# A change to a kernel

A Trainium2 kernel in raw Bass. Each change is traced through the code before it is run; then its result is given, and at the end why.

## The inputs

From the reference program:

~~~python
kernel_name = 'mk_early_fusion_d1_tok_img1024_r4_a06761'
~~~

The reference program's inputs, by name, type and shape:

~~~text
x: float32 [16, 3, 96, 96]
txt: float32 [16, 77, 256]
L0_tok_ln1_g: float32 [768]
L0_tok_ln1_b: float32 [768]
L0_tok_W_proj: float32 [768, 256]
L0_tok_b_proj: float32 [256]
L0_tok_ln2_g: float32 [256]
L0_tok_ln2_b: float32 [256]
L0_tok_cls_token: float32 [1, 1, 256]
L0_tok_pos_emb: float32 [1, 37, 256]
L0_attn_w_attn: float32 [768, 256]
L0_attn_w_proj: float32 [256, 256]
L0_ffn_gate_w: float32 [256, 8]
L0_ffn_w1: float32 [8, 256, 1024]
L0_ffn_b1: float32 [8, 1024]
L0_ffn_w2: float32 [8, 1024, 256]
L0_ffn_b2: float32 [8, 256]
~~~

## The kernel

This version passes the check below. Parts that the changes do not touch are left out, as marked.

~~~python
from contextlib import ExitStack
import concourse.bass as bass
from concourse import mybir
ALU = mybir.AluOpType
ACT = mybir.ActivationFunctionType
AX = mybir.AxisListType
F32 = mybir.dt.float32
BF16 = mybir.dt.bfloat16
F32R = mybir.dt.float32r
I32 = mybir.dt.int32
U32 = mybir.dt.uint32
LN_EPS = 1e-5
# ... lines 13 to 20 left out
def fusion_program(nc, x, txt, ln1_g, ln1_b, w_patch, b_patch, ln2_g, ln2_b, cls_token, pos_emb,
                   w_attn, w_proj, gate_w, w1, b1, w2, b2, out):
    B, C, HH, _ = x.shape
    S, E = txt.shape[1:]
    PS = 16
    G = HH // PS
    T = 1 + G * G + S
    R = B * G
    PD = C * PS * PS
    PC = PD // 128
# ... lines 31 to 51 left out
    HALF = B // 2
    TILES = G
    WP = G // 2
    PROJ, LOGITS = EC * T, 2 * EC * T
    RANKS = EC * T
    TELLS = RANKS + (SECOND + 1) * X
# ... lines 58 to 64 stand in the diff
            return ctx.enter_context(nc.sbuf_tensor(name, shape, dt))
        def sem(name):
            return ctx.enter_context(nc.semaphore(name))
        experts = sb("experts", [128, X, FC * E])
        w2_sb = experts[:, :, :].rearrange("p e (c d) -> p e c d", c=FC)
        w1_ring = sb("w1_ring", [128, RING, EC * F])
        w1_now = w1_ring[:, :, :].rearrange("p s (k f) -> p s k f", k=EC)
        rows_room = sb("rows_room", [128, B * E])
        rows = rows_room[0:T, 0:B * E].rearrange("p (b n) -> p b n", b=B)
# ... lines 74 to 83 left out
        px = carve(C * PS * HH).rearrange("p (c n) -> p c n", c=C)[0:R]
        pxT = carve(PC * G * R).rearrange("p (c u a v r) -> p c u a v r", c=PC, u=WP, a=2, v=2)
        w_patch_sb = carve(PC * E).rearrange("p (c e) -> p c e", c=PC)
        w_nat = carve(4 * EC * E).rearrange("p (n e) -> p n e", n=4 * EC)
        b1_nat = carve(128)[0:X * FC]
        pz = carve(TILES * E).rearrange("p (s n) -> p s n", s=TILES)[0:R]
        b_patch_bc = carve(E)[0:R]
        ln2_g_bc = carve(E)[0:R]
        ln2_b_bc = carve(E)[0:R]
        pos_bc = carve(WP * E).rearrange("p (w n) -> p w n", w=WP)[0:R]
        carve = carver(w1_ring[:, :, :].rearrange("p s n -> p (s n)"))
        cls_pos = carve(2 * E).rearrange("p (s n) -> p s n", s=2)[0:1]
        ln_rows = carve(PD // 2)[0:4]
        pxn = carve(4 * PD).rearrange("p (s n) -> p s n", s=4)[0:R]
# ... lines 98 to 134 left out
        before = sb("before", [T, T], BF16)
# ... lines 136 to 141 left out
        pg = sb("pg", [128, C, 2, PC // C])
        px_six = sb("px_six", [R, G, C, 6])
        pz_six = sb("pz_six", [R, G, 6])
        pmv = sb("pmv", [R, G, 2])
        prs = sb("prs", [R, G, 2])
        zmv = sb("zmv", [R, G, 2])
        zrs = sb("zrs", [R, G, 2])
# ... lines 149 to 198 left out
        bank = [ctx.enter_context(nc.psum_tensor(f"bank{i}", [128, 512], F32)) for i in range(8)]
# ... lines 200 to 203 left out
        pg_ready = sem("pg_ready")
        ld_z = sem("ld_z")
        ld_const = sem("ld_const")
        ld_nat = sem("ld_nat")
        ld_cls = sem("ld_cls")
        ld_txt = sem("ld_txt")
# ... lines 210 to 216 stand in the diff
        st_out = [sem("st_out0"), sem("st_out1")]
        pool_const = sem("pool_const")
        pool_chain = sem("pool_chain")
        cls_done = sem("cls_done")
        v_zero = sem("v_zero")
        v_ones = sem("v_ones")
# ... lines 223 to 227 left out
        px_Tcopied = sem("px_Tcopied")
# ... lines 229 to 232 left out
        pz_biased = sem("pz_biased")
        pz_scaled = sem("pz_scaled")
        pz_done = sem("pz_done")
# ... lines 236 to 248 left out
        xnT_copied = sem("xnT_copied")
# ... lines 250 to 298 left out
        act_split = sem("act_split")
        gelu_done = sem("gelu_done")
        y_ps = sem("y_ps")
        y_biased = sem("y_biased")
        blk_done = sem("blk_done")
        LN1_EARLY, PEELED = 3, 4
# ... lines 305 to 311 stand in the diff
                step(s, s % 2)
            with eng.Fori(2, B // 2 - 1) as i:
                step(2 * i, 0)
# ... lines 315 to 320 stand in the diff
            return n if not isinstance(n, int) or 0 <= n < B else None
        def early(index, least):
            return isinstance(index, int) and index < least
        block = ctx.enter_context(nc.Block())
        @block.sync
        def _(sp):
            xv = x.rearrange("b c (h p) w -> c b h (p w)", p=PS)
            for c in range(C):
                sp.dma_start(px[:, c, :], xv[c]).then_inc(ld_x[c], 16)
# ... lines 330 to 340 stand in the diff
            sp.dma_start(w_nat[:, 3 * EC:, :], w_proj.rearrange("(m p) e -> p m e", p=128)).then_inc(ld_nat, 16)
            sp.dma_start(cls_pos[:, 0, :], cls_token[0]).then_inc(ld_cls, 16)
            sp.dma_start(cls_pos[:, 1, :], pos_emb[0, 0:1, :]).then_inc(ld_cls, 16)
# ... lines 344 to 368 stand in the diff
            for e in range(X):
                sp.dma_start(w2_sb[:, e], w2[e].rearrange("(c p) d -> p c d", p=128)).then_inc(ld_w2[e], 16)
            def keep(b, par):
                sp.wait_ge(x2n_ready, b + 1)
                sp.dma_start(token_rows[bass.ds(b * T, T), :], x2[:, par, :]).then_inc(st_x2[par], 16)
            def load_w1(k):
                e = sp.value_load(blk_ex[0:1, k:k + 1], min_val=0, max_val=X - 1)
                if k >= RING:
                    sp.wait_ge(hid_ps, 2 * (k - RING + 1))
                sp.dma_start(w1_now[:, k % RING], w1[bass.ds(e, 1)].rearrange("e (k p) f -> p (e k) f", p=128))\
                    .then_inc(ld_w1[k % RING], 16)
            loop_by(2, sp, B - 2, keep)
            sp.wait_ge(blk_ex_done, 1)
# ... lines 382 to 385 left out
            sp.wait_ge(ld_blk[1], 16)
            sp.wait_ge(pv_ps, B)
            load_w1(2)
            sp.wait_ge(proj_ps, B)
            sp.dma_start(b2_bc, b2.partition_broadcast(128)).then_inc(ld_b2, 16)
            load_w1(3)
            sp.wait_ge(blk_ex_done, 2)
# ... lines 393 to 395 left out
        def _(pool):
# ... lines 397 to 435 left out
            def rstd(mv, rs, chain, base):
                n, m, _ = mv.shape
                pool.tensor_tensor(rs[:, :, 1], mv[:, :, 1], eps[0:n, 0:m], ALU.add).then_inc(chain, 1)
# ... lines 439 to 443 left out
            def tile_rstd(t):
                pool.wait_ge(pz_stats, t + 1)
                rstd(zmv[:, t:t + 1, :], zrs[:, t:t + 1, :], pz_pool, t).then_inc(pz_rstd, 1)
            def add_ln2_b(u):
                pool.tensor_tensor(pos_bc[:, u, :], pos_bc[:, u, :], ln2_b_bc, ALU.add).then_inc(posb_done, 1)
            for w in range(G):
                patch_rstd(w)
            pool.wait_ge(v_zero, 2)
            for v in range(2):
                ins = pool.memset(ones_pair[:, v, v * DK:(v + 1) * DK], 1.0)
# ... lines 454 to 464 stand in the diff
                pool.wait_ge(ln1_stats, n + 1)
                rstd(mv1[:, g, :], rs1[:, g, :], ln1_pool, 2 * n).then_inc(ln1_pool, 1)
                pool.wait_ge(ln1_pool, 2 * n + 2)
            def normalise(n, par):
                pool.tensor_tensor(xn[:, par, :], rows[:, n, :],
                                   mv1[:, n, 0:1].to_broadcast([T, E]), ALU.subtract).then_inc(xn_scaled, 1)
                pool.wait_ge(xn_scaled, n - 1)
                pool.tensor_tensor(xn[:, par, :], xn[:, par, :],
# ... lines 473 to 481 stand in the diff
                if k >= RING:
                    pool.wait_ge(blk_done, k - RING + 1)
                known = B if k >= EARLY else FIRST
                pool.indirect_dma_start(
                    out=blk_in[:, k % RING, :], out_offset=None, in_=token_rows[0:known * T, :],
# ... lines 487 to 491 left out
                    out=out_rows, out_offset=bass.IndirectOffsetOnAxis(ap=to_row[:, k:k + 1].bitcast(U32), axis=0),
                    in_=blk_out[:, k % 2, :], in_offset=None,
                    bounds_check=last_row, oob_is_err=False).then_inc(st_out[k % 2], 16)
            def attention(s, par):
                ahead, b = entry(s + 2), entry(s - 1)
# ... lines 497 to 502 stand in the diff
                    for image in range(2):
                        pool.wait_ge(st_x2[image], 16 * ((FIRST + 1 - image) // 2))
                    pool.wait_ge(from_row_done, 1)
                    load_block(0)
                    load_block(1)
# ... lines 508 to 528 left out
        def _(act):
            for n, vec in enumerate((ln1_g, ln1_b)):
                act.dma_start(ln_rows[2 * n:2 * n + 2, :], vec.rearrange("(u n) -> u n", u=PC // C)).then_inc(ld_ln, 16)
# ... lines 532 to 534 left out
            for u in range(PC // C):
                act.dma_start(w_patch_sb.rearrange("k (c u) e -> k u c e", c=C)[:, u],
                              w_patch.rearrange("(u k c) e -> u k c e", u=PC // C, c=C)[u]).then_inc(ld_patch, 16)
            act.wait_ge(pg_ready, 1)
            def patch_evict(w):
                first = patch_bank(w)
# ... lines 541 to 547 stand in the diff
            for w in range(G - 1):
                patch_evict(w)
            def keep_wT(g):
                act.wait_ge(wT_ps, g + 1)
                dst = w_attnT[:, :, g * 256:(g + 1) * 256] if g < 3 else w_projT[:, :, :]
                act.activation(dst, bank[6 + g % 2][:, :].rearrange("p (k n) -> p k n", k=EC), ACT.Copy)\
# ... lines 554 to 557 left out
            act.activation(b1T[:, :], bank[6][:, 0:X * FC], ACT.Copy).then_inc(wT_copied, 1)
            act.wait_ge(v_ones, 1)
            act.wait_ge(pairs_known, 1)
            A, V, OX = bank[0], bank[1], bank[7]
            def copy_xnT(n, par):
                act.wait_ge(xnT_ps, n + 1)
                if not early(n, 2):
                    act.wait_ge(v_ps, n - 1)
                act.activation(xnT[:, par, :, :], V[:, E:E + EC * T].rearrange("p (k t) -> p k t", k=EC),
                               ACT.Copy).then_inc(xnT_copied, 1)
            def copy_q(n):
                act.wait_ge(qk_ps, n + 1)
                if not early(n, 1):
# ... lines 571 to 576 left out
            def copy_v(n, par, more=True):
# ... lines 578 to 580 left out
                if not early(n, 2):
                    act.wait_ge(pv_ps, n - 1)
                act.activation(v_pad[:, par, :, 0:4:3, :],
                               V[0:T, 0:E].rearrange("p (g v d) -> p g v d", g=H // 2, v=2), ACT.Copy)\
                   .then_inc(v_copied, 1)
            copy_xnT(0, 0)
# ... lines 587 to 594 stand in the diff
                    act.wait_ge(logit_ps, r)
                act.activation(x2T[:, :, :], OX[:, 0:EC * T].rearrange("p (k t) -> p k t", k=EC),
                               ACT.Copy).then_inc(x2T_copied, 1)
            def keep_ranks():
                act.wait_ge(early_ranks_ps, 1)
                act.activation(count1[:, :], A[0:T, FIRST * X:(FIRST + 1) * X], ACT.Copy).then_inc(ranks_kept, 1)
# ... lines 601 to 605 left out
            def attention(s, par):
                f, n, m, r = entry(s), entry(s + 1), entry(s + 2), entry(s - 2)
                def copy_pT(g, copied=pT_copied):
                    act.wait_ge(pT_ps, NG * f + g + 1)
                    if g == 0 and not early(f, 1):
                        act.wait_ge(pv_ps, f)
                    act.activation(probsT[:, g, :, :, :],
                                   bank[2 + g][0:T, 0:HG * T].rearrange("p (c v t) -> p c v t", c=EC, v=2),
# ... lines 614 to 638 left out
                if m is not None:
                    copy_xnT(m, par)
# ... lines 641 to 648 left out
            def expert(k, par, split=True):
                e = act.value_load(blk_ex[0:1, bass.ds(k, 1)], min_val=0, max_val=X - 1)
                for c in range(FC):
                    if c % 4 == 0:
                        act.wait_ge(hid_ps, 2 * k + c // 4 + 1)
                        if not early(k, 2):
                            act.wait_ge(y_ps, k - 1)
                    ins = act.activation(actT[:, par, c, :],
                                         bank[2 * par + c // 4][:, c % 4 * 128:(c % 4 + 1) * 128],
# ... lines 658 to 678 left out
        def _(pe):
            pe.wait_ge(pool_const, 7)
            def keep_awake(times):
                for n in range(times):
                    pe.matmul(bank[6][0:T, 0:HG * T], ident_bf[:, :], mask_bf[:, :, :].rearrange("p h t -> p (h t)"),
                              start=True, stop=True)
            def patch_T(w):
                first = patch_bank(w)
                pe.wait_ge(px_norm, w + 1)
                if 2 <= w < G - 1:
                    pe.wait_ge(px_Tcopied, w - 1)
                for c in range(PC):
                    ins = pe.transpose(bank[first + c // 3][:, (c % 3) * R:(c % 3 + 1) * R],
                                       pxn[:, w % 4, c * 128:(c + 1) * 128], ident[0:R, 0:R])
                ins.then_inc(px_T, 1)
            def patch_mm(t, passes=range(PC)):
                a, u = t // WP, t % WP
# ... lines 696 to 705 stand in the diff
                    ins.then_inc(pz_ps, 1)
            def weight_T(g):
                if g == 0:
                    pe.wait_ge(ld_nat, 32)
                if g >= 2:
                    pe.wait_ge(wT_copied, g - 1)
                for k in range(EC):
                    for i in range(2):
                        ins = pe.transpose(bank[6 + g % 2][:, k * 256 + i * 128:k * 256 + (i + 1) * 128],
# ... lines 715 to 717 left out
            for c in range(C):
                ins = pe.transpose(bank[7][:, 4 * c:4 * c + 4], ln_rows.rearrange("r (k c) -> r c k", c=C)[:, c, :],
# ... lines 720 to 729 left out
            patch_mm(0, range(0, PC // 2))
            patch_T(3)
            patch_mm(0, range(PC // 2, PC))
# ... lines 733 to 735 left out
            patch_mm(1)
            patch_mm(2)
            weight_T(0)
            patch_mm(3)
            weight_T(1)
            patch_mm(4)
            weight_T(2)
            weight_T(3)
# ... lines 744 to 750 stand in the diff
                pe.wait_ge(xn_ready, n + 1)
                for k in range(EC):
                    ins = pe.transpose(V[:, E + k * T:E + (k + 1) * T], xn[:, par, k * 128:(k + 1) * 128],
                                       ident[0:T, 0:T])
                ins.then_inc(xnT_ps, 1)
            def project_qk(n, par):
                pe.wait_ge(xnT_copied, n + 1)
                for m in range(2 * EC):
                    for k in range(EC):
                        ins = pe.matmul(A[:, m * T:(m + 1) * T], w_attnT[:, k, m * 128:(m + 1) * 128],
                                        xnT[:, par, k, :], start=(k == 0), stop=(k == EC - 1))
                ins.then_inc(qk_ps, 1)
            def project_v(n, par):
                for k in range(EC):
                    ins = pe.matmul(V[0:T, 0:E], xnT[:, par, k, :], w_attnT[:, k, 2 * E:3 * E],
                                    start=(k == 0), stop=(k == EC - 1))
                ins.then_inc(v_ps, 1)
            def mask(g):
                pe.matmul(bank[2 + g][0:T, 0:HG * T], ident_bf[:, :],
# ... lines 770 to 795 left out
                                       ident[0:T, 0:T])
                ins.then_inc(x2T_ps, 1)
            def find_logits(r):
                pe.wait_ge(x2T_copied, r + 1)
                for k in range(EC):
                    ins = pe.matmul(OX[0:T, LOGITS:LOGITS + X], x2T[:, k, :], gate_sb[:, k, :],
# ... lines 802 to 814 stand in the diff
                def probs_T(g):
                    pe.wait_ge(exp_done, NG * f + g + 1)
                    for i in range(HG):
                        ins = pe.transpose(bank[2 + g][0:T, i * T:(i + 1) * T], probs[:, g, i, :], ident[0:T, 0:T])
                    ins.then_inc(pT_ps, 1)
                def probs_copied(g):
# ... lines 821 to 827 left out
                if f is not None:
                    pe.wait_ge(q_copied, f + 1)
                    pe.wait_ge(k_copied, 2 * f + 2)
                    for c in range(EC):
                        for j in range(PAIRS):
                            rows_j = slice(32 * j, 32 * j + 32)
                            ins = pe.matmul(bank[2 + j][0:T, c * 2 * T:(c + 1) * 2 * T], q_sb[rows_j, c, :],
                                            k_pair[rows_j, c, :, :].rearrange("p v t -> p (v t)"),
# ... lines 836 to 841 stand in the diff
                    normed_T(r, par)
                if isinstance(s, int) and s == FIRST + 2:
                    early_ranks()
                if n is not None:
                    project_qk(n, 1 - par)
                if b is not None:
                    pe.wait_ge(o_done, b + 1)
                    for k in range(EC):
                        ins = pe.matmul(O[0:T, PROJ:PROJ + E], oT[:, k, :], w_projT[:, k, :],
                                        start=(k == 0), stop=(k == EC - 1))
                    ins.then_inc(proj_ps, 1)
                if r is not None:
# ... lines 854 to 859 stand in the diff
                    pe.wait_ge(xnT_copied, n + 1)
                    project_v(n, 1 - par)
                if m is not None:
# ... lines 863 to 868 stand in the diff
                        for g in range(NG - 1):
                            next_mask(g)
                    probs_copied(2)
                    probs_copied(3)
                    if b is not None:
                        pe.wait_ge(resid_done, b + 1)
# ... lines 875 to 878 left out
                    if n is None:
                        pe.wait_ge(tokens_tagged, 1)
                        tell(V[:, 0:2 * EARLY], tagged1, FIRST, 0, 2).then_inc(tokens_ps, 1)
                    for v in range(2):
                        for j in range(PAIRS):
                            out = OX[32 * j:32 * j + 32, EC * T:2 * EC * T]
# ... lines 885 to 890 stand in the diff
                                out = O[32 * j:32 * j + 32, c * T:(c + 1) * T]
                                ins = pe.matmul(out, v_pad[:, par, PAIRS * c + j, 2 * v:2 * v + 2, :]
                                                .rearrange("p u d -> p (u d)"), probsT[:, j, c, v, :],
                                                start=(c == 0 and v == 0), stop=(v == 1), skip_group_check=True)
                    ins.then_inc(pv_ps, 1)
# ... lines 896 to 898 left out
            def block_T(k, slot):
                pe.wait_ge(ld_blk[slot], 16 // RING * (k - slot) + 16)
                if early(k, 1):
# ... lines 902 to 904 left out
                for c in range(EC):
                    ins = pe.transpose(bank[6][:, c * 128:(c + 1) * 128],
                                       blk_in[:, slot, c * 128:(c + 1) * 128], ident[:, :])
                ins.then_inc(blkT_ps, 1)
            def hidden(k, slot, halves=range(FC // 4)):
# ... lines 910 to 912 left out
                for n in halves:
                    if not early(k, 2):
                        pe.wait_ge(gelu_done, 2 * (k - 2) + n + 1)
                    for j in range(4):
                        f = 4 * n + j
                        for c in range(EC):
                            ins = pe.matmul(bank[2 * par + n][:, j * 128:(j + 1) * 128],
# ... lines 920 to 922 left out
            def down(k, par):
                pe.wait_ge(act_split, k - EARLY + 1)
                pe.wait_ge(y_biased, k - 1)
                for c in range(FC):
                    if c % (FC // 2) == 0:
                        pe.wait_ge(w2_split, 2 * (k - EARLY) + c // (FC // 2) + 1)
                    for n, (a, w) in enumerate(((act_up, w2_up), (act_up, w2_low), (act_low, w2_up))):
                        ins = pe.matmul(bank[4 + par][:, 0:E], a[:, c, :], w[:, c, :],
# ... lines 931 to 934 left out
            def down_whole(k, par, e, half):
                if half == 0 and not early(k, 2):
                    pe.wait_ge(y_biased, k - 1)
                pe.wait_ge(gelu_done, 2 * k + half + 1)
                for c in range(half * FC // 2, (half + 1) * FC // 2):
                    ins = pe.matmul(bank[4 + par][:, 0:E], actT[:, par, c, :], w2_sb[:, bass.ds(e, 1), c, :],
                                    start=(c == 0), stop=(c == FC - 1))
                if half:
# ... lines 943 to 955 left out
            tell(bank[5][:, 0:PIECES * EARLY], tagged1, FIRST, 2, 2 + PIECES).then_inc(weights_ps, 1)
# ... lines 957 to 997 left out
        def _(dve):
            patches = px.rearrange("r c (p w q) -> r c w p q", p=PS, w=G)
# ... lines 1000 to 1012 left out
                                  patches[:, :, w], pmv[:, w, 0:1], prs[:, w, 0:1],
                                  ALU.subtract, ALU.mult).then_inc(px_norm, 1)
            def last_evict():
                w = G - 1
                first = patch_bank(w)
                dve.wait_ge(px_T, w + 1)
                for c in range(PC):
                    src = bank[first + c // 3][:, (c % 3) * R:(c % 3 + 1) * R]
                    ins = dve.tensor_scalar(pxT[:, c, w // 2, :, w % 2, :], src.rearrange("p (a r) -> p a r", a=2),
                                            pg[:, c // 2, 0, c % 2:c % 2 + 1], pg[:, c // 2, 1, c % 2:c % 2 + 1],
                                            ALU.mult, ALU.add)
                ins.then_inc(last_Tcopied, 1)
# ... lines 1025 to 1031 stand in the diff
                dve.bn_aggr(zmv[:, t, :], pz_six[:, t, :]).then_inc(pz_stats, 1)
                dve.wait_ge(pz_stats, t + 1)
                dve.scalar_tensor_tensor(out=z, in0=z, scalar=zmv[:, t, 0:1], in1=ln2_g_bc,
                                         op0=ALU.subtract, op1=ALU.mult).then_inc(pz_scaled, 1)
            def tile_rows(t):
                z = pz[:, t, :]
                if t < WP:
                    dve.wait_ge(posb_done, t + 1)
                dve.wait_ge(pz_scaled, t + 1)
                dve.wait_ge(pz_rstd, t + 1)
                dve.scalar_tensor_tensor(out=z, in0=z, scalar=zrs[:, t, 0:1], in1=pos_bc[:, t % WP, :],
                                         op0=ALU.mult, op1=ALU.add).then_inc(pz_done, 1)
            dve.wait_ge(pool_const, 8)
            dve.tensor_reduce(in_pair[:, :], head_of[:, :].rearrange("p (j v) -> p v j", v=2), AX.X, ALU.add)\
               .then_inc(pairs_known, 1)
            dve.wait_ge(pg_ps, 1)
            dve.tensor_copy(pg[:, :, :, :].rearrange("p c n u -> p (c n u)"), bank[7][:, 0:4 * C]).then_inc(pg_ready, 1)
            patch_stats(0)
            patch_stats(1)
            for w in range(G - 2):
                patch_norm(w)
# ... lines 1053 to 1068 stand in the diff
                    dve.wait_ge(ld_rows[1], ROW_LOADS)
                for b in entries:
                    ins = dve.bn_stats(six1[:, b, :], rows[:, b, :])
                ins.then_inc(ln1_chain, 1)
                dve.wait_ge(ln1_chain, n + 1)
                for b in entries:
                    ins = dve.bn_aggr(mv1[:, b, :], six1[:, b, :])
                ins.then_inc(ln1_stats, 1)
            dve.wait_ge(ld_txt, 32)
            dve.wait_ge(ld_rows[0], ROW_LOADS)
            def ln1_norm(b):
                dve.wait_ge(ln1_pool, 2 * b + 2)
                dve.tensor_scalar(xn[:, b, :], rows[:, b, :], mv1[:, b, 0:1], rs1[:, b, 0:1],
                                  ALU.subtract, ALU.mult).then_inc(xn_ready, 1)
            ln1_statistics(0)
            ln1_statistics(1)
# ... lines 1085 to 1094 stand in the diff
                steps[0] += 1
            def linked():
                dve.wait_ge(r_chain, steps[0])
            def then(*results):
                for ins in results:
                    link(ins)
# ... lines 1101 to 1104 left out
            def shift_logits(first, last):
                shape = [T, last - first, X]
                over_x = lmax[:, first:last].unsqueeze(2).to_broadcast(shape)
# ... lines 1108 to 1111 left out
            def number_largest(first, last):
                key = lkey[:, first:last, :]
                linked()
                link(dve.scalar_tensor_tensor(out=key, in0=key, scalar=float(-X),
                                              in1=expert_no[:, :].unsqueeze(1).to_broadcast([T, last - first, X]),
                                              op0=ALU.mult, op1=ALU.add))
# ... lines 1118 to 1120 left out
            def choose(first, last):
                over_x = lfirst[:, first:last].unsqueeze(2).to_broadcast([T, last - first, X])
# ... lines 1123 to 1128 left out
            def compare_counts():
                dve.wait_ge(ranks_kept, 1)
                link(dve.tensor_tensor(many[:, :, 0:FULLS], count1[:, :].unsqueeze(2).to_broadcast([T, X, FULLS]),
                                       filled[:, 1:FULLS + 1].unsqueeze(1).to_broadcast([T, X, FULLS]), ALU.is_ge))
            def sum_full():
                linked()
                link(dve.tensor_reduce(nfull[:, :], many[:, :, 0:FULLS], AX.X, ALU.add))
            def end_full():
                linked()
                link(dve.tensor_tensor_scan(early_end[:, 1:], ones_f[:, :], nfull[:, :], 0.0, ALU.mult, ALU.add))
# ... lines 1139 to 1141 left out
            def compare_blocks(n, ends):
                linked()
                link(dve.tensor_tensor(blk_cmp[:, 0:n, :], blk_no[0:1, 0:n].unsqueeze(2).to_broadcast([1, n, X]),
                                       ends.unsqueeze(1).to_broadcast([1, n, X]), ALU.is_ge))
            def count_ends(n):
                linked()
                link(dve.tensor_reduce(blk_ex_f[:, 0:n], blk_cmp[:, 0:n, :], AX.X, ALU.add))
# ... lines 1149 to 1152 left out
            def early_slots():
                dve.wait_ge(ranks_kept, 2)
                link(dve.scalar_tensor_tensor(out=slot_of[:, 0:FIRST, :],
                                              in0=early_end[:, 0:X].unsqueeze(1).to_broadcast([T, FIRST, X]),
                                              scalar=float(SLOT), in1=ranks[:, 0:FIRST, :],
                                              op0=ALU.mult, op1=ALU.add))
            def find_left_over():
                linked()
                link(dve.scalar_tensor_tensor(out=left_over[:, :, :],
                                              in0=early_end[:, 1:].unsqueeze(1).to_broadcast([T, FIRST, X]),
                                              scalar=float(SLOT), in1=slot_of[:, 0:FIRST, :],
                                              op0=ALU.mult, op1=ALU.is_le))
            def push_left_over():
                linked()
                link(dve.scalar_tensor_tensor(out=slot_of[:, 0:FIRST, :], in0=left_over[:, :, :], scalar=float(AWAY),
                                              in1=slot_of[:, 0:FIRST, :], op0=ALU.mult, op1=ALU.add))
# ... lines 1169 to 1171 left out
            def sum_slots(n):
                linked()
                link(dve.tensor_reduce(pos_f[:, 0:n], slot_of[:, 0:n, :], AX.X, ALU.add))
# ... lines 1175 to 1185 left out
            def find_blocks(into, n, first, blocks):
                linked()
                link(dve.tensor_tensor(into[:, :, :], slot_f[:, 1, 0:n].unsqueeze(2).to_broadcast([T, n, blocks]),
                                       blk_no[:, first:first + blocks].unsqueeze(1).to_broadcast([T, n, blocks]),
                                       ALU.is_equal))
            def find_slots(first, last):
                shape = [T, last - first, SLOT]
                dve.tensor_tensor(in_slot[:, first:last, :], slot_f[:, 0, first:last].unsqueeze(2).to_broadcast(shape),
                                  slot_no[:, :].unsqueeze(1).to_broadcast(shape), ALU.is_equal)\
                   .then_inc(in_slot_done, 1)
            def tag(into, blocks, first, last):
                shape = [T, into.shape[1], last - first, into.shape[3]]
                linked()
                return dve.tensor_tensor(into[:, :, first:last, :], blocks[:, :, :].unsqueeze(2).to_broadcast(shape),
                                         tags[:, 0:into.shape[1], first:last].unsqueeze(3).to_broadcast(shape),
                                         ALU.mult)
            def read_tokens(bank_part, first, n):
                link(dve.tensor_copy(token_of[:, first:first + n], bank_part[:, 0:n]))
                linked()
                link(dve.scalar_tensor_tensor(out=token_of[:, first:first + n], in0=token_of[:, first:first + n],
                                              scalar=float(T), in1=bank_part[:, n:2 * n],
                                              op0=ALU.mult, op1=ALU.add))
                linked()
                dve.tensor_scalar(from_row[:, first:first + n], token_of[:, first:first + n], float(-T), 0.0,
                                  ALU.add, ALU.max).then_inc(from_row_done, 1)
            def sum_exps(part):
                link(dve.tensor_reduce(lsum[:, part], lexp[:, part, :], AX.X, ALU.add))
# ... lines 1213 to 1220 left out
            def read_weights(bank_part, first, n):
                return dve.tensor_reduce(slot_weight[:, first:first + n],
                                         bank_part.rearrange("p (n k) -> p k n", n=PIECES), AX.X, ALU.add)
            dve.wait_ge(pool_const, 14)
            A, V, O, OX = bank[0], bank[1], bank[6], bank[7]
# ... lines 1226 to 1229 left out
            def ln2_norm(b, par):
                dve.wait_ge(ln2_rstd, b + 1)
                if not early(b, 2):
# ... lines 1233 to 1235 left out
            def attention(s, par):
# ... lines 1237 to 1240 left out
                def largest(g):
                    dve.wait_ge(scores_ps, NG * f + g + 1)
                    dve.tensor_reduce(smax[:, g, :], bank[2 + g][0:T, 0:HG * T].rearrange("p (h t) -> p h t", h=HG),
                                      AX.X, ALU.max).then_inc(max_done, 1)
                def subtract_largest(g):
                    dve.wait_ge(max_done, NG * f + g + 1)
                    if g == 0 and not early(f, 1):
                        dve.wait_ge(pT_ps, NG * f)
                    dve.tensor_tensor(probs[:, g, :, :],
                                      bank[2 + g][0:T, 0:HG * T].rearrange("p (h t) -> p h t", h=HG),
                                      smax[:, g, :].unsqueeze(2).to_broadcast([T, HG, T]),
# ... lines 1252 to 1261 left out
                if b is not None:
                    dve.wait_ge(pv_ps, b + 1)
                    dve.wait_ge(rsum_done, b + 1)
                    if not early(b, 1):
# ... lines 1266 to 1268 left out
                if f is not None:
# ... lines 1270 to 1280 left out
                        end_full()
                    largest(3)
                    if routing:
                        cap_full()
                    subtract_largest(2)
                    if routing:
# ... lines 1287 to 1292 stand in the diff
                        keep_experts(0, EARLY)
                if isinstance(s, int) and s + LN1_EARLY < len(LN1_GROUPS):
                    ln1_statistics(s + LN1_EARLY)
                if choosing:
                    keep_logits(r)
                if ending:
# ... lines 1299 to 1301 left out
                if b is not None:
                    res = x2[:, 1 - par, RES:RES + E]
                    dve.wait_ge(proj_ps, b + 1)
                    if not early(b, 2):
                        dve.wait_ge(st_x2[1 - par], 8 * (b - (1 - par)))
                    dve.tensor_tensor(res, O[0:T, PROJ:PROJ + E], rows[:, b, :], ALU.add).then_inc(resid_done, 1)
# ... lines 1308 to 1320 left out
                        weight_piece(first_part, 1)
                    dve.wait_ge(ln2_chain, b + 1)
                if f is not None and not routing:
                    dve.wait_ge(pT_ps, NG * f + 3)
                    if not early(f, 1):
                        dve.wait_ge(pv_ps, f)
# ... lines 1327 to 1332 stand in the diff
                    dve.bn_aggr(mv2[:, 1 - par, :], six2[:, 1 - par, :]).then_inc(ln2_stats, 1)
                if choosing:
                    number_largest(0, FIRST)
                    first_largest(0, FIRST)
                    choose(0, FIRST)
                if routing:
# ... lines 1339 to 1352 left out
            def copy_block(k, par):
                dve.wait_ge(blkT_ps, k + 1)
                if not early(k, 2):
                    dve.wait_ge(hid_ps, 2 * (k - 1))
                dve.tensor_copy(blkT[:, par, :, :], bank[6][:, 0:E].rearrange("p (c t) -> p c t", c=EC))\
# ... lines 1358 to 1370 left out
            def lower_w2(k, half, e):
                part = slice(half * FC // 2, (half + 1) * FC // 2)
                dve.wait_ge(w2_upper, 2 * (k - EARLY) + half + 1)
                dve.tensor_tensor(w2_low[:, part, :], w2_sb[:, bass.ds(e, 1), part, :],
                                  w2_up[:, part, :].bitcast(F32), ALU.subtract).then_inc(w2_split, 1)
            def finish_block(k, slot, e):
# ... lines 1377 to 1379 left out
                if not early(k, 2):
                    dve.wait_ge(st_out[par], 8 * (k - par))
                dve.tensor_tensor(y, bank[4 + par][:, 0:E], b2_bc[:, e, :], ALU.add).then_inc(y_biased, 1)
                dve.wait_ge(y_biased, k + 1)
                dve.wait_ge(ld_blk[slot], 16 // RING * (k - slot) + 16)
                dve.scalar_tensor_tensor(out=y, in0=y, scalar=slot_weight[:, bass.ds(k, 1)],
                                         in1=blk_in[:, slot, RES:RES + E], op0=ALU.mult, op1=ALU.add)\
                   .then_inc(blk_done, 1)
            def turn(base, off, slot, known):
                k = base + off
                split_act(k, slot % 2)
                for half in range(2):
                    lower_w2(k, half, expert_of((base, off), known))
# ... lines 1393 to 1398 left out
            dve.tensor_scalar(to_row[:, 0:EARLY], token_of[:, 0:EARLY], float(-T), None, ALU.add)\
# ... lines 1400 to 1403 left out
            read_weights(bank[5][:, 0:PIECES * EARLY], 0, EARLY).then_inc(early_weights, 1)
# ... lines 1405 to 1413 left out
            then(dve.tensor_tensor(count[:, :], count1[:, :], late[:, SECOND, :], ALU.add),
                 dve.tensor_tensor(ranks[:, FIRST:, :], late[:, 0:SECOND, :],
                                   count1[:, :].unsqueeze(1).to_broadcast([T, SECOND, X]), ALU.add))
            then(dve.tensor_tensor(many[:, :, :], count[:, :].unsqueeze(2).to_broadcast([T, X, NFULL]),
                                   filled[:, :].unsqueeze(1).to_broadcast([T, X, NFULL]), ALU.is_gt))
            then(dve.tensor_reduce(nblk[:, :], many[:, :, :], AX.X, ALU.add))
            then(dve.tensor_tensor_scan(blk_end[:, :], ones_f[:, :], nblk[:, :], 0.0, ALU.mult, ALU.add))
            then(dve.tensor_tensor(late_end[:, :], blk_end[:, :], early_end[:, 1:], ALU.subtract))
            link(dve.scalar_tensor_tensor(out=start[:, :], in0=late_end[:, :], scalar=float(EARLY), in1=nblk[:, :],
                                          op0=ALU.add, op1=ALU.subtract))
            compare_blocks(LATE, late_end[0:1, :])
            link(dve.scalar_tensor_tensor(out=slot_of[:, :, :], in0=start[:, :].unsqueeze(1).to_broadcast([T, B, X]),
                                          scalar=float(SLOT), in1=ranks[:, :, :], op0=ALU.mult, op1=ALU.add))
# ... lines 1427 to 1431 left out
            link(dve.tensor_tensor(pos_f[:, 0:FIRST], pos_f[:, 0:FIRST], away[:, :], ALU.add))
# ... lines 1433 to 1457 left out
            then(dve.tensor_tensor(vacant[:, late_blocks], vacant[:, late_blocks], token_of[:, late_blocks], ALU.add))
            dve.tensor_scalar(to_row[:, late_blocks], vacant[:, late_blocks], float(-T), None, ALU.add)\
# ... lines 1460 to 1473 left out
            for half in range(2):
                lower_w2(k, half, expert_of((0, k), last))
# ... lines 1476 to 1481 left out
def kernel(**inputs):
# ... lines 1483 to 1488 left out
    for name in _INS:
        a = _np.ascontiguousarray(inputs[name])
        arrays[f"in_{name}_dram"] = a
        args.append(nc.dram_tensor(f"in_{name}_dram", a.shape, _mybir.dt.from_np(a.dtype),
# ... lines 1493 to 1496 left out
    args.append(nc.dram_tensor("out_0_dram", shape, _mybir.dt.float32, kind="ExternalOutput").ap())
# ... lines 1498 to 1500 left out
~~~

## The check

Each version is built for the chip and then run in the instruction-level simulator with its race detector on. The run must end, and the outputs must be finite and agree with the reference within bounds. A version can fail by a data race, a semaphore race, a deadlock, NaN or inf, wrong values, a read of memory that it has not written, or a refusal by the build. The simulator fills memory that was never written with NaN and refuses most reads of bytes that still belong to an earlier tile. The race detector takes semaphore waits and drains, with what follows from them, as order. Queue order serves between TensorE's matmuls and transposes, except in the row-tile case below; on another engine it does not order a compute instruction's write after an earlier compute instruction's read, whatever the distance. It also counts as data races, when nothing orders them, two engines on one PSUM bank and 32-partition quadrant, reads included; two matmuls from different row tiles of one tiling mode into one bank and quadrant; and two Pool instructions in which different Q7 cores both read or both write the same 16 partitions, the cores being counted from each operand's start partition. A wait on an engine's compute instruction covers its earlier compute instructions. Most reads of SBUF or PSUM bytes last written under another tensor's name are refused, padding included.

## Change 1, to the kernel above

~~~diff
--- before.py
+++ after.py
@@ -58,7 +58,6 @@
     assert EARLY == RING and LATE >= (B * T - EARLY * SLOT + X * (SLOT - 1)) // SLOT
     assert EARLY + LATE <= AWAY // SLOT and FIRST + 1 >= B - 2
     token_rows = nc.dram_tensor("token_rows", [B * T, 2 * E], F32)
-    patch_rows = nc.dram_tensor("patch_rows", [G, R, E], F32)
     out_rows = out.rearrange("b t d -> (b t) d")
     with ExitStack() as ctx:
         def sb(name, shape, dt=F32):
@@ -210,7 +209,6 @@
         ld_rows = [sem("ld_rows0"), sem("ld_rows1")]
         ld_w2 = [sem(f"ld_w2_{e}") for e in range(X)]
         ld_w1 = [sem(f"ld_w1_{s}") for s in range(RING)]
-        st_patch = [sem("st_patch0"), sem("st_patch1")]
         st_x2 = [sem("st_x2_0"), sem("st_x2_1")]
         ld_blk = [sem(f"ld_blk{s}") for s in range(RING)]
         ld_b2 = sem("ld_b2")
@@ -305,7 +303,7 @@
         later = -(-(B - 4) // PEELED)
         LN1_GROUPS = [range(0, 1), range(1, 2), range(2, 4)] + [range(n, min(n + later, B)) for n in range(4, B, later)]
         PATCH_LOADS = 16 * (PC // C)
-        Z_LOADS = 16 * 5
+        Z_LOADS = 16 * (3 + 2 * WP)
         ROW_LOADS = 16 * 2 * WP
         def attention_steps(eng, step):
             for s in range(PEELED):
@@ -315,6 +313,8 @@
                 step(2 * i + 1, 1)
             for s in range(B - 2, B + 1):
                 step(s, s % 2)
+        def product_bank(t):
+            return 6 if t == TILES - 1 else 4 + t % 2
         def patch_bank(w):
             return 6 if w == G - 1 else 2 * (w % 2)
         def entry(n):
@@ -330,11 +330,12 @@
             sp.wait_ge(ld_x[C - 1], 16)
             for dst, vec in ((b_patch_bc, b_patch), (ln2_g_bc, ln2_g), (ln2_b_bc, ln2_b)):
                 sp.dma_start(dst, vec.partition_broadcast(R)).then_inc(ld_z, 16)
-            pos_v = pos_emb[0:1, 1:1 + G * G, :].rearrange("a (h u v) e -> v a h u e", u=WP, v=2)
+            pos_v = pos_emb[0:1, 1:1 + G * G, :].rearrange("a (h u v) e -> v h a u e", u=WP, v=2)
             half = HALF * G
             for v in range(2):
-                sp.dma_start(pos_bc[v * half:(v + 1) * half, :, :], pos_v[v].to_broadcast([HALF, G, WP, E]))\
-                  .then_inc(ld_z, 16)
+                for u in range(WP):
+                    sp.dma_start(pos_bc[v * half:(v + 1) * half, u, :],
+                                 pos_v[v, :, :, u, :].to_broadcast([G, HALF, E])).then_inc(ld_z, 16)
             sp.wait_ge(ld_patch, PATCH_LOADS)
             sp.wait_ge(ld_z, Z_LOADS)
             sp.dma_start(w_nat[:, 0:3 * EC, :], w_attn.rearrange("(m p) e -> p m e", p=128)).then_inc(ld_nat, 16)
@@ -344,25 +345,18 @@
             sp.dma_start(gate_sb[:, :, :], gate_w.rearrange("(k p) x -> p k x", p=128)).then_inc(ld_const, 16)
             sp.dma_start(b1_nat[:, :], b1.rearrange("x (c p) -> (x c) p", p=128)).then_inc(ld_const, 16)
             sp.dma_start(rows[T - S:T, :, :], txt.rearrange("b s e -> s b e")).then_inc(ld_txt, 16)
-            sp.wait_ge(cls_done, 1)
-            sp.dma_start(rows[0:1, :, :], cls_pos[:, 0:1, :].to_broadcast([1, B, E])).then_inc(ld_txt, 16)
-            def store_tile(t):
-                sp.wait_ge(pz_done, t + 1)
-                sp.dma_start(patch_rows[t], pz[:, t, :]).then_inc(st_patch[t % 2], 16)
             def place_tile(t):
                 a, u = t // WP, t % WP
-                sp.wait_ge(st_patch[t % 2], 16 * (t // 2 + 1))
+                sp.wait_ge(pz_done, t + 1)
                 for v in range(2):
                     w = 1 + 2 * u + v
                     sp.dma_start(rows[w:w + G * (G - 1) + 1:G, a * HALF:(a + 1) * HALF, :],
-                                 patch_rows[t, v * half:(v + 1) * half, :].rearrange("(b h) e -> h b e", h=G))\
-                      .then_inc(ld_rows[a], 16)
-            for a in range(2):
-                for t in range(a * WP, (a + 1) * WP):
-                    store_tile(t)
-                    if t > a * WP:
-                        place_tile(t - 1)
-                place_tile((a + 1) * WP - 1)
+                                 pz[v * half:(v + 1) * half, t, :]).then_inc(ld_rows[a], 16)
+            for t in range(TILES):
+                place_tile(t)
+                if t == 0:
+                    sp.wait_ge(cls_done, 1)
+                    sp.dma_start(rows[0:1, :, :], cls_pos[:, 0:1, :].to_broadcast([1, B, E])).then_inc(ld_txt, 16)
             for a in range(2):
                 sp.wait_ge(ld_rows[a], ROW_LOADS)
             sp.wait_ge(wT_copied, 5)
@@ -454,11 +448,9 @@
             ins.then_inc(v_ones, 1)
             pool.wait_ge(ld_z, Z_LOADS)
             pool.wait_ge(px_norm, G)
-            add_ln2_b(0)
-            tile_rstd(0)
-            add_ln2_b(1)
-            add_ln2_b(2)
-            for t in range(1, TILES - 2):
+            for u in range(WP):
+                add_ln2_b(u)
+            for t in range(TILES - 1):
                 tile_rstd(t)
             def ln1_rstd(n):
                 g = slice(LN1_GROUPS[n].start, LN1_GROUPS[n].stop)
@@ -473,9 +465,7 @@
                                    rs1[:, n, 0:1].to_broadcast([T, E]), ALU.mult).then_inc(xn_ready, 1)
             ln1_rstd(0)
             ln1_rstd(1)
-            tile_rstd(TILES - 2)
             ln1_rstd(2)
-            tile_rstd(TILES - 1)
             pool.wait_ge(xn_ready, 2)
             last_row = pool.to_reg(B * T - 1)
             def load_block(k):
@@ -497,6 +487,8 @@
                 if ahead is not None:
                     pool.wait_ge(xnT_ps, s + 1)
                     normalise(ahead, par)
+                if early(s, 1):
+                    tile_rstd(TILES - 1)
                 if isinstance(s, int) and s + LN1_EARLY < len(LN1_GROUPS):
                     ln1_rstd(s + LN1_EARLY)
                 if isinstance(s, int) and s == B:
@@ -541,7 +533,8 @@
                 act.wait_ge(px_T, w + 1)
                 for c in range(PC):
                     src = bank[first + c // 3][:, (c % 3) * R:(c % 3 + 1) * R]
-                    ins = act.activation(pxT[:, c, w // 2, :, w % 2, :], src.rearrange("p (a r) -> p a r", a=2),
+                    ins = act.activation(pxT[:, c, w // 2, :, w % 2, :].rearrange("p a (h b) -> p a h b", h=G),
+                                         src.rearrange("p (a b h) -> p a h b", a=2, h=G),
                                          ACT.Identity, bias=pg[:, c // 2, 1, c % 2:c % 2 + 1],
                                          scale=pg[:, c // 2, 0, c % 2:c % 2 + 1])
                 ins.then_inc(px_Tcopied, 1)
@@ -587,8 +580,8 @@
             copy_q(0)
             copy_k(0, 0)
             copy_k(0, 1)
+            copy_xnT(1, 1)
             copy_v(0, 0)
-            copy_xnT(1, 1)
             def copy_x2T(r):
                 act.wait_ge(x2T_ps, r + 1)
                 if not early(r, 1):
@@ -696,10 +689,10 @@
                 pe.wait_ge(px_Tcopied, min(2 * u + 2, G - 1))
                 if u == WP - 1:
                     pe.wait_ge(last_Tcopied, 1)
-                if t >= 2:
+                if 2 <= t < TILES - 1:
                     pe.wait_ge(pz_biased, t - 1)
                 for c in passes:
-                    ins = pe.matmul(bank[4 + t % 2][0:R, 0:E],
+                    ins = pe.matmul(bank[product_bank(t)][0:R, 0:E],
                                     pxT[:, c, u, a, :, :].rearrange("p v r -> p (v r)"), w_patch_sb[:, c, :],
                                     start=(c == 0), stop=(c == PC - 1))
                 if c == PC - 1:
@@ -744,7 +737,6 @@
             pe.wait_ge(wT_copied, 3)
             pe.wait_ge(ld_const, 32)
             pe.transpose(bank[6][:, 0:X * FC], b1_nat[:, :], ident[0:X * FC, 0:X * FC]).then_inc(wT_ps, 1)
-            patch_mm(5)
             pe.wait_ge(wT_copied, 5)
             A, V, O, OX = bank[0], bank[1], bank[6], bank[7]
             def norm_T(n, par):
@@ -802,13 +794,11 @@
                                     start=(k == 0), stop=(k == EC - 1))
                 ins.then_inc(logit_ps, 1)
             norm_T(0, 0)
-            pe.wait_ge(px_Tcopied, G - 1)
-            project_qk(0, 0)
-            project_v(0, 0)
-            norm_T(1, 1)
-            pe.wait_ge(pz_biased, TILES)
+            pe.wait_ge(pz_biased, TILES - 1)
             for g in range(NG):
                 mask(g)
+            project_qk(0, 0)
+            norm_T(1, 1)
             pe.wait_ge(v_ones, 1)
             def attention(s, par):
                 f, n, m, b, r = entry(s), entry(s + 1), entry(s + 2), entry(s - 1), entry(s - 2)
@@ -836,6 +826,8 @@
                                             start=False, stop=(c == EC - 1))
                             if c == EC - 1:
                                 ins.then_inc(scores_ps, 1)
+                if early(s, 1):
+                    project_v(0, 0)
                 if r is not None:
                     if b is not None:
                         pe.wait_ge(rsum_done, b + 1)
@@ -854,6 +846,8 @@
                     find_logits(r)
                 if f is not None:
                     probs_T(0)
+                if early(s, 1):
+                    patch_mm(TILES - 1, range(0, PC // 2))
                 if n is not None:
                     if f is not None:
                         pe.wait_ge(v_copied, f + 1)
@@ -863,6 +857,8 @@
                     norm_T(m, par)
                 if f is not None:
                     probs_T(1)
+                    if early(s, 1):
+                        patch_mm(TILES - 1, range(PC // 2, PC))
                     probs_T(2)
                     probs_T(3)
                     if n is not None:
@@ -885,6 +881,8 @@
                             ins = pe.matmul(out, ones_pair[:, v, :], probsT[:, j, :, v, :],
                                             start=(v == 0), stop=(v == 1), skip_group_check=True)
                     ins.then_inc(sums_ps, 1)
+                    if early(s, 1):
+                        pe.wait_ge(pz_biased, TILES)
                     for c in range(EC):
                         for v in range(2):
                             for j in range(PAIRS):
@@ -1025,7 +1023,7 @@
             def tile_stats(t):
                 z = pz[:, t, :]
                 dve.wait_ge(pz_ps, t + 1)
-                dve.tensor_tensor(z, bank[4 + t % 2][0:R, 0:E], b_patch_bc, ALU.add).then_inc(pz_biased, 1)
+                dve.tensor_tensor(z, bank[product_bank(t)][0:R, 0:E], b_patch_bc, ALU.add).then_inc(pz_biased, 1)
                 dve.wait_ge(pz_biased, t + 1)
                 dve.bn_stats(pz_six[:, t, :], z).then_inc(pz_chain, 1)
                 dve.wait_ge(pz_chain, t + 1)
@@ -1053,16 +1051,20 @@
                 patch_stats(w + 2)
             patch_norm(G - 2)
             patch_norm(G - 1)
+            dve.wait_ge(ld_z, Z_LOADS)
+            tile_stats(0)
             last_evict()
             dve.wait_ge(ld_z, Z_LOADS)
-            tile_stats(0)
             tile_rows(0)
+            tile_stats(1)
             dve.wait_ge(ld_cls, 32)
             dve.tensor_tensor(cls_pos[:, 0, :], cls_pos[:, 0, :], cls_pos[:, 1, :], ALU.add)\
                .then_inc(cls_done, 1)
-            for t in range(1, TILES - 2):
-                tile_stats(t)
-                tile_rows(t)
+            tile_stats(2)
+            tile_rows(1)
+            tile_rows(2)
+            tile_stats(3)
+            tile_rows(3)
             def ln1_statistics(n):
                 entries = LN1_GROUPS[n]
                 if entries.start <= HALF < entries.stop:
@@ -1085,10 +1087,8 @@
             ln1_norm(0)
             tile_stats(TILES - 2)
             ln1_norm(1)
+            ln1_statistics(2)
             tile_rows(TILES - 2)
-            ln1_statistics(2)
-            tile_stats(TILES - 1)
-            tile_rows(TILES - 1)
             steps = [0]
             def link(ins):
                 ins.then_inc(r_chain, 1)
@@ -1287,6 +1287,8 @@
                         compare_blocks(EARLY, early_end[0:1, 1:])
                         early_slots()
                     subtract_largest(3)
+                    if early(s, 1):
+                        tile_stats(TILES - 1)
                     if routing:
                         count_ends(EARLY)
                         find_left_over()
@@ -1327,6 +1329,8 @@
                     dve.tensor_copy(probsT[:, 2, :, :, :],
                                     bank[4][0:T, 0:HG * T].rearrange("p (c v t) -> p c v t", c=EC, v=2))\
                        .then_inc(pT2_copied, 1)
+                if early(s, 1):
+                    tile_rows(TILES - 1)
                 if r is not None and not choosing:
                     keep_logits(r)
                 if b is not None:
~~~

### Trace

1. Hunks in order.
- `patch_rows` and `st_patch` go, so tiles no longer pass through DRAM.
- `Z_LOADS` becomes 16*(3+2*WP), and `product_bank` sends the last tile to bank 6.
- The position load is split by `u`, with `h` outermost.
- `place_tile` reads `pz` directly, and the class row is sent after tile 0.
- Pool: all `add_ln2_b` first, then `tile_rstd` for t in range(TILES-1), then ln1 work. The last `tile_rstd` moves into attention step 0.
- ACT: `patch_evict` permutes (b h) to (h b), and `copy_xnT(1, 1)` precedes `copy_v(0, 0)`.
- PE: bank and wait of `patch_mm`. `patch_mm(5)` and `project_v(0, 0)` move into step 0, with a `pz_biased` wait before the O matmuls.
- DVE: order of `tile_stats`/`tile_rows`, with the last tile inside step 0.

2. Size of G. The old PE code issues `patch_mm(0)` to `patch_mm(5)` and TILES = G. The new DVE code runs tiles 0 to 3, then TILES-2 and TILES-1. So G = TILES = 6 and WP = 3.

3. Position load. `pos_v[v, :, :, u, :]` is [6, 1, E], broadcast to [6, HALF, E], and its destination is 6*HALF partitions. Counts agree, and row h*HALF+b receives the position of h. `ld_z` gets 3 + 6 = 9 loads, 144, equal to `Z_LOADS`. This closes.

4. `place_tile`. The source is 6*HALF rows of `pz`; the destination is [6, HALF, E] at partition step 6 in dim 0. Both SBUF sides take partitions from dim 0 only. `pz_done` >= t+1 covers the write in `tile_rows(t)`. Each half a gets 3 tiles times 2 loads = 96 = `ROW_LOADS`. The source is read as h-major.

5. Are all eviction columns h-major? `patch_evict` reads `"p (a b h) -> p a h b"` and runs for w = 0 to 4. Column w = 5 is written by `last_evict`, which still uses `src.rearrange("p (a r) -> p a r", a=2)`, that is, b-major. Tiles with u = 2 and v = 1 (t = 2 and t = 5) would carry b-major rows into an h-major placement, so image and row would be exchanged for the patches of w = 5. With several images per half this is a value fault, provided the run reaches the output.

6. DVE start. `tile_stats(0)` now precedes `last_evict`. It needs `pz_ps` 1, from the second half of `patch_mm(0)`, which follows `patch_T(3)`. That needs `px_norm` 4 and `px_Tcopied` 2. DVE has already issued `patch_norm(5)`, so nothing there hangs. `patch_mm(2)` needs `last_Tcopied`, and `last_evict` comes before `tile_stats(2)`.

7. DVE and Pool through tiles 0 to 3. Pool waits `ld_z` 144 and `px_norm` 6, issues three `add_ln2_b`, then `tile_rstd(0)` on `pz_stats` 1. DVE `tile_rows(0)` waits `posb_done` 1 and `pz_rstd` 1, both delivered. `tile_stats(1)`, the class add, `tile_stats(2)`, `tile_rows(1)`, `tile_rows(2)`, `tile_stats(3)` and `tile_rows(3)` follow. `pz_stats` is then 4, because each `tile_stats` increments it once, at `bn_aggr`. Pool has finished `tile_rstd(3)`. PE refills banks 4 and 5 on `pz_biased` t-1: tile 4 waits for 3. SP places tiles 0 to 3 and the class row, which together with the text load meets `ld_txt` 32 and `ld_rows[0]` 96.

8. The next waits on the two queues. DVE runs `ln1_statistics(0)` and `ln1_statistics(1)`, giving `ln1_stats` 2. Then comes `ln1_norm(0)`, whose first line is `dve.wait_ge(ln1_pool, 2 * b + 2)`, so 2. Only after it stands `tile_stats(TILES - 2)`.
Pool's loop is `for t in range(TILES - 1): tile_rstd(t)`, so its last trip is t = 4: `pool.wait_ge(pz_stats, t + 1)`, so 5. Only after the loop stands `ln1_rstd(0)`.

9. Can another instruction meet either wait? `ln1_pool` is raised by `ln1_rstd`, through the chain argument of `rstd` and its closing `.then_inc(ln1_pool, 1)`. `tile_rstd` passes `pz_pool` instead and raises `pz_rstd`. Pool has reached no `ln1_rstd`, so `ln1_pool` is 0. The fifth `pz_stats` is the `bn_aggr` of `tile_stats(4)`, behind the blocked `ln1_norm(0)`. Each queue runs its waits in program order.
So DVE waits for `ln1_pool` 2, behind Pool's wait for `pz_stats` 5, which stands behind DVE's wait. That is a closed cycle. The old loop ended at TILES-3 = 3 and put `tile_rstd(TILES - 2)` after `ln1_rstd(1)`, outside this cycle.

10. Do the omitted lines change this? The part left out of `rstd` cannot reorder Pool's issue, and the DVE calls from `ln1_statistics(1)` to `tile_stats(TILES - 2)` are all printed. The cycle stands.

11. Remaining places. In step 0, bank 6 gets tile 5 after `wT_copied` 5, and the O matmuls wait `pz_biased` 6, so DVE's read is covered. The last `tile_rstd` comes after `normalise(2, 0)` on Pool; `tile_stats(5)` on DVE precedes `tile_rows(5)`, which needs `pz_rstd` 6. `w2` loads follow both `ld_rows` waits, so `pxT` and `w_patch_sb` stay valid for the late matmul. `bank[1]` is shared by `project_v(0, 0)` and `norm_T(1, 1)` at different columns; `copy_xnT(1, 1)` now comes first on ACT, matching PE. The waits that order this bank are partly in omitted lines.

12. Ranking. The b-major column of step 5 would give wrong numbers only at the end of a finished run. The cycle of step 8 does not depend on timing and comes before attention starts. The forecast is a deadlock between DVE at `ln1_norm(0)` and Pool at `tile_rstd(4)`.

Verdict before the run: it deadlocks (chance of passing: 2 in 100).

### Result

The version deadlocked.

~~~text
DeadlockException: Deadlock detected!
simulate(): machine quiescent with 59 timeline(s) still parked — deadlock:
  core 0 I-1967: parked on SemWait { wait: SyncWait { sync_type: semaphore, id: 164, ant_name: Some("xn_ready"), wait_mode: sem_ge_imm, wait_value: Some(1), wait_reg: None }, receive_overhead_ns: 29 }
  core 0 I-3790: parked on SemWait { wait: SyncWait { sync_type: semaphore, id: 162, ant_name: Some("ln1_pool"), wait_mode: sem_ge_imm, wait_value: Some(2), wait_reg: None }, receive_overhead_ns: 7 }
[cut]
~~~

## Trying a fix

Steps 8 and 9 found it: I-3790 is DVE's wait for `ln1_pool` 2; I-1967, PE's wait for `xn_ready` 1, follows. Pool's fifth `tile_rstd` must follow `ln1_rstd(1)`. Also mended: `last_evict` (step 5), and `project_v(0, 0)`, unordered after ACT's bank 1 read. The message is cut.

~~~diff
--- before.py
+++ after.py
@@ -451,5 +451,5 @@
             for u in range(WP):
                 add_ln2_b(u)
-            for t in range(TILES - 1):
+            for t in range(TILES - 2):
                 tile_rstd(t)
             def ln1_rstd(n):
@@ -466,4 +466,5 @@
             ln1_rstd(0)
             ln1_rstd(1)
+            tile_rstd(TILES - 2)
             ln1_rstd(2)
             pool.wait_ge(xn_ready, 2)
@@ -828,4 +829,5 @@
                                 ins.then_inc(scores_ps, 1)
                 if early(s, 1):
+                    pe.wait_ge(xnT_copied, 2)
                     project_v(0, 0)
                 if r is not None:
@@ -1017,5 +1019,6 @@
                 for c in range(PC):
                     src = bank[first + c // 3][:, (c % 3) * R:(c % 3 + 1) * R]
-                    ins = dve.tensor_scalar(pxT[:, c, w // 2, :, w % 2, :], src.rearrange("p (a r) -> p a r", a=2),
+                    ins = dve.tensor_scalar(pxT[:, c, w // 2, :, w % 2, :].rearrange("p a (h b) -> p a h b", h=G),
+                                            src.rearrange("p (a b h) -> p a h b", a=2, h=G),
                                             pg[:, c // 2, 0, c % 2:c % 2 + 1], pg[:, c // 2, 1, c % 2:c % 2 + 1],
                                             ALU.mult, ALU.add)
~~~

`ln1_rstd(0)` now releases `ln1_norm(0)`, and `tile_stats(TILES - 2)` releases the moved `tile_rstd`. All six eviction columns become h-major. `xnT_copied` 2 orders `copy_xnT(1, 1)` before the write to bank 1, and PE has already issued the transposes that it needs. The left-out waits of `copy_v` likely include `v_ps`. A small `B` could make step 0's `ln1_statistics(3)` wait for `ld_rows[1]` before `tile_rows(5)`. A pass is likely. Chance of passing: 80 in 100.

The patched version passed the check.

The run confirms that the moved fifth `tile_rstd` cures the deadlock; the patched version was not run on a chip. The try says that it must follow `ln1_rstd(1)`, which is too strict: DVE's `tile_stats(TILES - 2)` waits behind `ln1_norm(0)` alone, so against this cycle a place after `ln1_rstd(0)` is enough. No run tested the `last_evict` hunk or the `xnT_copied` 2 wait alone, so no run shows that either is needed; the case for them rests on the code, and for the wait partly on lines left out. What that wait rules out is a TensorE write to `bank[1]` during ACT's read of it, which the check counts as a data race. The forecast guessed at the left-out waits of `copy_v`, and its concern about a small `B` did not show in this run.

## Why change 1 failed

The deciding rule is program order: each engine runs its waits in the order of the code, so a signal behind a blocked wait cannot be given. The Trainium skill's page on debugging hangs names an unsatisfiable set of semaphore waits as a cause of a hang, so a chip would hang too; not run. Before the change, Pool's loop ended at tile 3 and `tile_rstd(TILES - 2)` stood after `ln1_rstd(1)`, which kept the two queues apart.

The trace in hindsight. The forecast was right; steps 8 and 9 decided it. Step 11 left the order on `bank[1]` partly open. There `project_v(0, 0)` writes a bank that ACT reads in `copy_xnT(1, 1)`, and the printed PE lines between have no wait on `xnT_copied` 2. The patched version adds one; the result does not settle whether the failing version would have raced, since it stopped first, and some PE lines there are left out. Step 5's b-major column in `last_evict` is gone from the patched version, which permutes it to (h b); its wrong values were not run. Step 9's statement on `ln1_pool` rests on `rstd`, of which a part is left out.

To carry over. When a wait is moved ahead of other work on one engine, list what that engine signals after it, and check that the engine which must meet the wait does not first wait for one of those signals, directly or through another engine.
